# A change to a kernel

A Trainium2 kernel in raw Bass. Each change is traced through the code before it is run; then its result is given, and at the end why.

## The inputs

From the reference program:

~~~python
kernel_name = 'mk_gnn_preln_d2_gnn_r8_27dfb2'
~~~

The reference program's inputs, by name, type and shape:

~~~text
x: float32 [6250, 512]
src: int32 [100000]
dst: int32 [100000]
L0_gnn_W_src: float32 [512, 512]
L0_gnn_b_src: float32 [512]
L0_gnn_W_dst: float32 [512, 512]
L0_gnn_b_dst: float32 [512]
L0_gnn_W_val: float32 [512, 512]
L0_gnn_b_val: float32 [512]
L0_gnn_attn_l: float32 [8, 64]
L0_gnn_attn_r: float32 [8, 64]
L1_gnn_W1: float32 [512, 512]
L1_gnn_b1: float32 [512]
L1_gnn_W2: float32 [512, 512]
L1_gnn_b2: float32 [512]
~~~

## The kernel

This version passes the check below. Parts that the changes do not touch are left out, as marked.

~~~python
import numpy as np
import concourse.bass as bass
from concourse import mybir
from contextlib import ExitStack
F32 = mybir.dt.float32
BF16 = mybir.dt.bfloat16
F16 = mybir.dt.float16
I32 = mybir.dt.int32
ALU = mybir.AluOpType
ACT = mybir.ActivationFunctionType
AX = mybir.AxisListType
ds = bass.ds
P = 128
N, E, D, H = 6250, 100000, 512, 8
F = D // H
KC = D // P
TILES = -(-N // P)
NP = TILES * P
LAST = N - (TILES - 1) * P
J = -(-E // P)
# ... lines 21 to 23 left out
SUMS = 8
HOTS = 8
AW = D + H
# ... lines 27 to 35 left out
CUT = Cut(2)
CHUNK_BLOCKS = -(-J // P)
UNITS = J // 2
RING = (6, 12)
SIXTH = -(-2 ** 16 // 6)
TWELFTH = -(-2 ** 16 // 12)
GE = CUT.edges
GROUPS = CUT.groups
SP = CUT.steps
# ... lines 45 to 51 stand in the diff
WORD = 1023
MSGS = 3
PAIRS = 3
WB = 12
ROW = 391
# ... lines 57 to 67 left out
NA = -(-TILES // KT)
# ... lines 69 to 79 left out
SETTLED = UNITS
# ... lines 81 to 83 left out
class Step:
    def __init__(self, k, j, count, inner, turn=None):
        self.k, self.j, self.count, self.inner, self.turn = k, j, count, inner, turn
    def live(self, lag=0):
        return self.inner or 0 <= self.k - lag < self.count
    def past(self, n, lag=0):
        return self.inner or self.k - lag >= n
def pipelined(eng, count, unroll, lag, body, tail=0):
    lo = -(-(lag + unroll) // unroll) * unroll
    hi = lo + (count - tail - lo) // unroll * unroll
    for k in range(lo):
        body(Step(k, k % unroll, count, False, k // unroll))
    if hi > lo:
        with eng.Fori(0, (hi - lo) // unroll) as i:
            for j in range(unroll):
                body(Step(i * unroll + (lo + j), j, count, True, i + lo // unroll))
    for k in range(max(lo, hi), count + lag):
        body(Step(k, k % unroll, count, False, k // unroll))
def build(nc, x, src, dst, W_src, b_src, W_dst, b_dst, W_val, b_val, attn_l, attn_r, W1, b1, W2, b2, out):
    ctx = ExitStack()
    with ctx:
        def sb(name, shape, dt=F32):
            return ctx.enter_context(nc.sbuf_tensor(name, shape, dt))
        def ps(name, shape):
            return ctx.enter_context(nc.psum_tensor(name, shape, F32))
        def sem(name):
            return ctx.enter_context(nc.semaphore(name))
# ... lines 111 to 127 left out
        big = sb("big", [P, TILES * AW])
        edge = sb("edge", [P, 2 * J * H])
# ... lines 130 to 133 left out
        bias = sb("bias", [P, D])
# ... lines 135 to 138 left out
        iota = sb("iota", [P, P])
# ... lines 140 to 146 left out
        tile0 = sb("tile0", [P, CUT.blocks])
# ... lines 148 to 155 left out
        twoc = sb("twoc", [P, 1])
        eler_hots = sb("eler_hots", [P, TILES * 2 * H])
        src_flat = sb("src_flat", [P, SP + SP // 2 + SP], I32)
        need_i = sb("need_i", [P, CUT.blocks], I32)
# ... lines 160 to 166 stand in the diff
        ind = sb("ind", [P, TILES])
        small = sb("small", [P, 8, TILES])
        er_idx = sb("er_idx", [P, TILES], I32)
        zeros = sb("zeros", [P, ZW])[:, :]
        need_row = src_flat[0:1, 0:SP // 2]
        slot_row = [src_flat[0:1, SP // 2 + n * SP:SP // 2 + (n + 1) * SP] for n in range(2)]
# ... lines 173 to 177 left out
        hots = sb("hots", [P, HOTS * 2 * P])
        el = edge[:, 0:J * H].rearrange("p (j h) -> p j h", h=H)
        top = edge[:, J * H:2 * J * H].rearrange("p (j h) -> p j h", h=H)
        w_step = edge[:, 0:SP * 2 * H].rearrange("p (w q) -> p w q", q=2 * H)
        w_rows = edge[:, SP * 2 * H:SP * 2 * H + 2 * GE * H].rearrange("p (b n) -> p b n", b=2)
        w_row_of = [w_rows[:, b, :] if b < 2 else None for b in range(CUT.blocks)]
        msgs = edge[:, SP * 2 * H:SP * 2 * H + MSGS * 2 * AW].rearrange("p (m c n) -> p m c n", m=MSGS, n=AW)
        gcn_ring = edge[:, 0:2 * RING[1] * D].rearrange("p (s n) -> p s n", n=D)
        xr_ring = edge[:, 0:XR * D].rearrange("p (s n) -> p s n", n=D)
# ... lines 187 to 192 stand in the diff
        iota_i = small[:, 4:7, :].rearrange("p s t -> p (s t)")[:, 0:P].bitcast(I32)
        W_src_sb = wmat[:, :, 0:D]
        rows = rows_w[:, :, 0:D]
        setup = edge[:, J * H + J:J * H + J + (KC + 4) * D].rearrange("p (s n) -> p s n", n=D)
# ... lines 197 to 199 left out
        seek_ring = edge[:, J * H + J:J * H + J + 2 * SEEK * ROW].bitcast(I32).rearrange("p (s n) -> p s n", n=ROW)
# ... lines 201 to 274 left out
        agg_ps = sum_ps + half_ps
        w_ps = [bank[:, 0:WB * 2 * H].rearrange("p (w q) -> p w q", q=2 * H) for bank in (sum_ps[3], half_ps[3])]
        ends_kept, tabs_kept, tabs_in, chunks_in = map(sem, ("ends_kept", "tabs_kept", "tabs_in", "chunks_in"))
        pad_set, const_set, ident_set, edges_kept, fold_in, edges_in, dst_in = map(sem, (
            "pad_set", "const_set", "ident_set", "edges_kept", "fold_in", "edges_in", "dst_in"))
        firsts_in = sem("firsts_in")
        borders_in, bval_in = sem("borders_in"), sem("bval_in")
        dve_setup, folded = sem("dve_setup"), sem("folded")
        x_in = [sem(f"x_in{c}") for c in range(TILES // XL + 1)]
        stat_set, ln_set, std_set, h_set, h_turned, hT_set, eler_set, eler_sum = map(sem, (
            "stat_set", "ln_set", "std_set", "h_set", "h_turned", "hT_set", "eler_set", "eler_sum"))
        ht_in = x_in[0:HT]
        far_dist, far_set = sem("far_dist"), sem("far_set")
        er_kept, er_first_in, w_placed_odd = map(sem, ("er_kept", "er_first_in", "w_placed_odd"))
        el_kept, er_zeroed, v_sum, v_set, step_of_set = map(sem, (
            "el_kept", "er_zeroed", "v_sum", "v_set", "step_of_set"))
        wval_in, fold_loads = fold_in, 6
        v_kept = [sem("v_kept0"), sem("v_kept1")]
        el_in = [sem("el_in0"), sem("el_in1")]
        stepdst_in = sem("stepdst_in")
        er_in, w_kept = map(sem, ("er_in", "w_kept"))
        er_scattered = [sem("er_scattered0"), sem("er_scattered1")]
        w_in = [sem(f"w_in{k}") for k in range(CUT.blocks)]
        dve_prep, pe_prep, er_idx_set, w_exp = map(sem, ("dve_prep", "pe_prep", "er_idx_set", "w_exp"))
        lasts_in, counted, elerT_set, eler_turned = map(sem, ("lasts_in", "counted", "elerT_set", "eler_turned"))
        seek_in = [sem("seek_in0"), sem("seek_in1")]
        w_turned, w_placed, big_zeroed = map(sem, ("w_turned", "w_placed", "big_zeroed"))
        low_kept, src_hot_set, el_summed, a_hot_set, el_masked, el_picked = map(sem, (
# ... lines 303 to 317 stand in the diff
        xb_set, w_ps_set, msg_set = sem("xb_set"), sem("w_ps_set"), sem("msg_set")
        rden_set, xr_scaled, x1_set, x1_stat, x1_var, x1_std, x1_rstd, x1_nmr = map(sem, (
            "rden_set", "xr_scaled", "x1_set", "x1_stat", "x1_var", "x1_std", "x1_rstd", "x1_nmr"))
        xr_in, xr_before = low_in, [low_before[n] + 16 * len(range(n, PCOLS // Q, XR)) for n in range(XR)]
        x1_kept = [sem("x1_kept0"), sem("x1_kept1")]
        mids = []
        for n in ("gcn1", "gcn2"):
            mids.append(dict(
                w_in=sem(f"{n}_w_in"), y_set=sem(f"{n}_y_set"), h_set=sem(f"{n}_h_set"), turned=sem(f"{n}_turned"),
                hT_set=sem(f"{n}_hT_set"), summed=sem(f"{n}_summed"), tab_set=sem(f"{n}_tab_set"),
                seeded=sem(f"{n}_seeded"), kept=[sem(f"{n}_kept0"), sem(f"{n}_kept1")]))
        b_in = [sem("b1_in"), sem("b2_in")]
        b_added, relu_set, out_set = map(sem, ("b_added", "relu_set", "out_set"))
        x1_in = x_in + [sem(f"x1_in{n}") for n in range(len(x_in), OS)]
        x1_before = [16 + low_before[n] if n < HT else 16 if n < len(x_in) else 0 for n in range(OS)]
        x1_early_in, out_kept = sem("x1_early_in"), sem("out_kept")
# ... lines 334 to 346 left out
        waits_passed = {eng: sem(f"waits_passed_{eng}") for eng in ("pool", "dve")}
        def wait_alone(name, eng, which, value):
            eng.wait_ge(which, value)
            eng.sem_inc(waits_passed[name], 1)
# ... lines 351 to 356 left out
        def _(dve):
# ... lines 358 to 361 left out
            def issue(ins):
                prep[0] += 1
                ins.then_inc(dve_prep, 1)
# ... lines 365 to 566 left out
            def pick(s):
# ... lines 568 to 579 left out
                if s.live(2):
# ... lines 581 to 583 left out
                    dve.tensor_tensor(picked[:, par, :, :, :],
                                      sum_ps[(s.j - 2) % 4][:, 0:Q * NA * H].rearrange("p (q h a) -> p q h a", q=Q, h=H),
                                      a_hot[:, par, :, :].unsqueeze(2).to_broadcast([P, Q, H, NA]),
                                      ALU.mult).then_inc(el_masked, 1)
                if s.live(3):
                    g, par = s.k - 3, (s.j - 3) % 2
                    dve.wait_ge(el_masked, g + 1)
                    dve.tensor_reduce(edge[:, ds(g * (Q * H), Q * H)].rearrange("p (q h) -> p q h", h=H),
                                      picked[:, par, :, :, :], AX.X, ALU.add).then_inc(el_picked, 1)
            pipelined(dve, PCOLS // Q, 4, 3, pick)
            dve.wait_ge(el_picked, PCOLS // Q)
            def carries(local, back):
# ... lines 596 to 606 left out
                if back:
                    did(dve.tensor_tensor_scan(carry_row[:, 2, 0:P][:, ::-1], carry_row[:, 1, 0:P][:, ::-1],
                                               carry_row[:, 0, 0:P][:, ::-1], -BIG, ALU.add, ALU.max))
                else:
                    did(dve.tensor_tensor_scan(carry_row[:, 2, 1:P + 1], carry_row[:, 1, 0:P],
                                               carry_row[:, 0, 0:P], -BIG, ALU.add, ALU.max))
# ... lines 613 to 616 left out
                for h in range(H):
                    issue(dve.scalar_tensor_tensor(top[:, :, h], pen_tail if back else pen_head, carry[:, h:h + 1],
                                                   top[:, :, h], ALU.add, ALU.max))
                settle()
            turns = [("dst", b) for b in range(0, CUT.blocks, 2)] + [("src", b) for b in range(0, CHUNK_BLOCKS, 4)]
            def to_turn(i):
                side, b = turns[i]
                if side == "dst":
                    if b == 0:
# ... lines 626 to 632 stand in the diff
                    n = min(4, CHUNK_BLOCKS - b) * P
                    issue(dve.tensor_copy(b_f[:, i % 2, 0:n], src_i_of[:, b * P:b * P + n]))
                marks[f"block{i}"] = prep[0]
            def take_turned(i):
                side, b = turns[i]
                turned()
                if side == "dst":
                    got = tr[i % 2][:, :].rearrange("p (b c w) -> p b w c", b=2, c=2)
# ... lines 641 to 647 stand in the diff
            for i in range(2):
                to_turn(i)
            dve.wait_ge(er_in, 16)
            dve.wait_ge(er_first_in, 16)
            for h in range(H):
                issue(dve.tensor_tensor_scan(top[:, :, h], cont[:, 0:J], er[:, :, h], carry[:, h:h + 1], ALU.mult, ALU.add))
# ... lines 654 to 659 left out
            def scores(at):
                did(dve.tensor_tensor(el[:, at, :], el[:, at, :], top[:, at, :], ALU.add))
                did(dve.scalar_tensor_tensor(el[:, at, :], el[:, at, :], SLOPE, el[:, at, :], ALU.mult, ALU.max))
# ... lines 663 to 689 left out
            for b in range(CUT.blocks):
                n_w = min(P, SP - b * P)
                for q in range(4):
                    i = 4 * b + q
                    if i % 2 == 0:
                        dve.wait_ge(w_turned, i + 1)
                        dve.tensor_copy(w_step[:, b * P:b * P + n_w, 4 * q:4 * q + 4],
                                        tr[0][:, :].rearrange("p (q w) -> p w q", q=4)[:, 0:n_w, :]).then_inc(w_placed, 1)
# ... lines 698 to 700 left out
            def load_offs(k):
                return nc.values_load_multi_w_load_instructions(
                    slot_i[0:1, ds(k, OFFS)], engines=(mybir.EngineType.DVE,), min_val=0,
                    max_val=(TILES - 1) * AW, skip_runtime_bounds_check_because="clamped when the table is made")[1]
            def aggregate_weighted(a):
                offs, need, slot = [None], [None], [None]
                def step(s):
                    if s.j % OFFS == 0:
                        if s.live():
                            _, need[0] = nc.values_load_multi_w_load_instructions(
                                need_row[:, ds(s.turn * WB + s.j // 2, OFFS // 2)],
                                engines=(mybir.EngineType.DVE,), min_val=1, max_val=UNITS,
                                skip_runtime_bounds_check_because="clamped when the table is made")
                            _, slot[0] = nc.values_load_multi_w_load_instructions(
                                slot_row[0][:, ds(s.k, OFFS)], engines=(mybir.EngineType.DVE,), min_val=0,
                                max_val=(RING[0] - 1) * 2 * AW, skip_runtime_bounds_check_because="masked when the table is made")
                        offs[0] = load_offs(s.k)
                    if s.live():
                        weights = w_ps[s.j // WB][:, s.j % WB, :].rearrange("p (c h) -> p c h", c=2)
                        if s.j % WB == 0:
                            dve.wait_ge(w_ps_set, s.turn * 2 + (s.j // WB + 1))
                        if s.j % 2 == 0:
                            dve.wait_ge(a["rows_ready"], need[0][s.j % OFFS // 2] & WORD)
                        got = rows_wmat[:, ds(slot[0][s.j % OFFS], 2 * AW)].rearrange("p (c n) -> p c n", c=2)
                        dve.tensor_tensor(msgs[:, s.j % MSGS, :, 0:D].rearrange("p c (h f) -> p c h f", f=F),
                                          got[:, :, 0:D].rearrange("p c (h f) -> p c h f", f=F),
                                          weights.unsqueeze(3).to_broadcast([P, 2, H, F]), ALU.mult).then_inc(msg_set, 1)
                    if s.live(LAG):
                        w, bank = s.k - LAG, (s.j - LAG) % PAIRS
                        dve.wait_ge(a["step_sum"], w + 1)
                        if s.past(1, LAG):
                            dve.wait_ge(a["acc_added"], 2 * w)
                        o = offs[0][s.j % OFFS]
                        for half, bank_ps in enumerate((sum_ps[bank], half_ps[bank])):
                            part = big[:, ds(o + half * (AW // 2), AW // 2)]
# ... lines 736 to 755 stand in the diff
            def bank_out(m, s, lag):
                if s.live(lag):
                    t, par = s.k - lag, (s.j - lag) % 2
                    dve.wait_ge(m["turned"], t + 1)
                    if s.past(2, lag):
# ... lines 761 to 763 left out
            dve.wait_ge(agg[0]["acc_added"], 2 * SP)
            den = big[:, :].rearrange("p (t n) -> p t n", n=AW)[:, :, D:AW]
# ... lines 766 to 771 left out
            def begin_tile(s):
                t = s.k
                a_t = acc(t).rearrange("p (h f) -> p h f", f=F)
                dve.tensor_tensor(a_t, a_t, rden[:, t, :].unsqueeze(2).to_broadcast([P, H, F]),
                                  ALU.mult).then_inc(xr_scaled, 1)
                dve.wait_ge(xr_in[s.j], (t - s.j) * (16 // XR) + (16 + xr_before[s.j]))
                dve.scalar_tensor_tensor(xr_ring[:, s.j, :], bias[:, :], ind[:, ds(t, 1)], xr_ring[:, s.j, :],
                                         ALU.mult, ALU.add).then_inc(xb_set, 1)
# ... lines 780 to 784 left out
            def tile_scale(t, par, reused):
# ... lines 786 to 790 left out
                dve.tensor_scalar(nmr[:, par:par + 1], mv[:, par, 0:1], rstd[:, par:par + 1], -1.0,
                                  ALU.mult, ALU.mult).then_inc(x1_nmr, 1)
# ... lines 793 to 812 left out
            dve.wait_ge(agg[1]["acc_added"], SP)
            def between(s):
                if s.live():
                    t = s.k
                    dve.scalar_tensor_tensor(acc(t), acc(t), dinv[:, ds(t, 1)], bias[:, :],
                                             ALU.mult, ALU.add).then_inc(mids[1]["y_set"], 1)
                bank_out(mids[1], s, 2)
                if s.live(4):
                    t = s.k - 4
                    dve.wait_ge(mids[1]["seeded"], t + 1)
                    dve.scalar_tensor_tensor(acc(t), b2_row, small[:, 6, ds(t, 1)], acc(t),
                                             ALU.mult, ALU.add).then_inc(b_added, 1)
            dve.wait_ge(b_in[1], 16)
            pipelined(dve, TILES, 2, 4, between)
            dve.wait_ge(b_added, TILES)
            def rectify(t):
                dve.tensor_scalar(acc(t), acc(t), dinv[:, t:t + 1], 0.0, ALU.mult, ALU.max).then_inc(relu_set, 1)
            def add_x1(t):
                if t == 0:
                    dve.wait_ge(x1_early_in, 16 * EARLY_X1)
                if t >= EARLY_X1:
                    n, turn = (t - EARLY_X1) % OS, (t - EARLY_X1) // OS
                    dve.wait_ge(x1_in[n], 16 * turn + (16 + x1_before[n]))
                dve.wait_ge(relu_set, t + 1)
                dve.tensor_tensor(acc(t), acc(t), x1_buffer(t), ALU.add).then_inc(out_set, 1)
            def settled(k):
                t = k - LAG - SETTLED
                if 0 <= t - 1 < TILES:
                    add_x1(t - 1)
                if 0 <= t < TILES:
# ... lines 843 to 849 stand in the diff
                          x[c * XL * P:(c + 1) * XL * P, :].rearrange("(t p) d -> p t d", p=P)).then_inc(x_in[c], 16)
        @block.sync
        def _(sp):
            with nc.allow_non_contiguous_dma(reason="last dst of every row of the search"):
# ... lines 854 to 879 left out
            sp.dma_start(bias[:, :], on_all(b_val)).then_inc(bval_in, 16)
# ... lines 881 to 902 left out
            sp.dma_start(er_tab[0:EP, :].rearrange("(p j) h -> p (j h)", j=J).rearrange("p (r n) -> p r n", n=ZW),
                         zeros.unsqueeze(1).to_broadcast([P, J * H // ZW, ZW])).then_inc(er_zeroed, 16)
# ... lines 905 to 916 left out
            for bank, lo, n, rows_in in low_blocks():
                sp.dma_start(by_block[0:rows_in, lo:lo + n, :], low_T[0:rows_in, lo:lo + n, :]).then_inc(low_kept, 16)
            sp.wait_ge(low_kept, 16 * len(low_blocks()))
            def load_tabs():
                sp.wait_ge(ends_kept, 16)
                sp.wait_ge(tabs_kept, 48)
                sp.dma_start(ends_row[:, 0:UNITS], ends_tab).then_inc(tabs_in, 16)
                for n in range(2):
                    sp.dma_start(slot_row[n], slot_tab[n].rearrange("b p -> (b p)")[0:SP].rearrange(
                        "(a n) -> a n", a=1)).then_inc(tabs_in, 16)
                with nc.allow_non_contiguous_dma(reason="the count of every second step"):
# ... lines 928 to 937 stand in the diff
                    sp.wait_ge(far_dist, s.k - 3)
                if not s.inner and s.k == ER_LOAD:
                    all_landed(sp, er_scattered, TILES)
                    sp.dma_start(er.rearrange("p j h -> p (j h)"),
                                 er_tab[0:EP, :].rearrange("(p j) h -> p (j h)", j=J)).then_inc(er_in, 16)
                sp.dma_start(low_all[:, s.j, :], low_tab[ds(s.k * Q, Q), :].rearrange("q n -> (q n)").rearrange(
                    "(a n) -> a n", a=1).broadcast_to([P, Q * P])).then_inc(low_in[s.j], 16)
            pipelined(sp, PCOLS // Q, 4, 0, load_low, tail=PCOLS // Q - ER_LOAD)
            with nc.allow_non_contiguous_dma(reason="one step of the tables per partition"):
# ... lines 947 to 952 left out
            for half, at in enumerate(halves):
                at = slice(at.start * H, at.stop * H)
                sp.wait_ge(w_exp, half + 1)
                sp.dma_start(by_part[:, at], edge[:, at]).then_inc(w_kept, 16)
            sp.wait_ge(tabs_in, 64)
            count_rows(agg[0])
            sp.wait_ge(msg_set, SP)
            sp.wait_ge(agg[0]["onehot_set"], SP)
            def load_xr(t, slot):
                sp.dma_start(xr_ring[:, slot, :], x[ds(t * P, P), :]).then_inc(xr_in[slot], 16)
# ... lines 963 to 967 left out
            def keep_table(m, tab, s, lag):
                if s.live(lag):
                    t, par = s.k - lag, (s.j - lag) % 2
                    sp.wait_ge(m["tab_set"], t + 1)
                    sp.dma_start(tab[ds(t * P, P), :], rows[:, 6 + par, :]).then_inc(m["kept"][par], 16)
# ... lines 973 to 1002 left out
        def _(pool):
# ... lines 1004 to 1040 left out
            def collect_dst():
                pool.wait_ge(dve_prep, marks["gidx"])
                for b in range(CUT.blocks):
                    pool.indirect_dma_start(dst_i_of[:, b, :], None, dst_rows,
                                            bass.IndirectOffsetOnAxis(ap=gidx[:, b:b + 1], axis=0)).then_inc(stepdst_in, 16)
            pool.wait_ge(el_kept, 16)
            pool.wait_ge(edges_in, 16)
            def collect(lo, hi):
                for n in range(lo, hi):
# ... lines 1050 to 1052 left out
                    pool.indirect_dma_start(el[:, at, :], None, el_tab, bass.IndirectOffsetOnAxis(
                        ap=src_flat[:, at:at + 1], axis=0)).then_inc(el_in[n // AHEAD % 2], 16)
# ... lines 1055 to 1065 left out
            pool.indirect_dma_start(carry[:, :], None, er_node, bass.IndirectOffsetOnAxis(
                ap=dst_i[:, 0:1], axis=0)).then_inc(er_first_in, 16)
            collect(EARLY, GCOLS)
            pool.wait_ge(dve_prep, marks["carry_in"][0])
            pool.memset(big[:, ringed + W_EXTRA:], 0.0).then_inc(big_zeroed, 1)
            pool.wait_ge(w_kept, 32)
            for b in range(CUT.blocks):
                pool.indirect_dma_start(w_row_of[b], None, w_tab,
                                        bass.IndirectOffsetOnAxis(ap=gidx[:, b:b + 1], axis=0)).then_inc(w_in[b], 16)
            def gather(tab, a, ring, done):
                units, ends = a["units"], None
                for g in range(UNITS):
                    u, past = g % units, g - units
                    if past >= 0:
                        if past % ENDS == 0:
# ... lines 1081 to 1092 stand in the diff
            gather(v_tab, agg[0], gat_ring, msg_set)
            def residual(s):
                if s.live():
                    t = s.k
                    wait_alone("pool", pool, xr_scaled, t + 1)
                    wait_alone("pool", pool, xb_set, t + 1)
                    pool.tensor_tensor(acc(t), acc(t), xr_ring[:, s.j, :], ALU.add).then_inc(x1_set, 1)
            pipelined(pool, TILES, XR, 0, residual)
            pool.wait_ge(x1_set, TILES)
            all_kept(pool, mids[0]["kept"])
            gather(h2_tab, agg[1], gcn_ring, agg[1]["step_sum"])
            all_kept(pool, mids[1]["kept"])
            gather(h3_tab, agg[2], gcn_ring, agg[2]["step_sum"])
        @block.scalar
        def _(act):
# ... lines 1108 to 1111 left out
            def load_ht(t, slot):
                act.dma_start(ht_ring[:, slot, :], ht_tab[ds(t, 1), :, :].rearrange("a p n -> p (a n)")).then_inc(ht_in[slot], 16)
            def deviations(n, at):
                act.wait_ge(ln_set, 9 * n + 7)
                act.activation(ln[:, 3, at], ln[:, 1, at], ACT.Sqrt, bias=epsc[:, 0:1]).then_inc(std_set, 1)
                act.wait_ge(ln_set, 9 * n + 9)
            deviations(0, slice(GROUPED[0], GROUPED[1]))
            for k in range(TILES + 6):
# ... lines 1120 to 1122 left out
                if k < TILES:
# ... lines 1124 to 1126 left out
                    act.activation(rows[:, 2 + t % 2, :], first(t), ACT.Relu,
                                   bias=ln[:, 1, t:t + 1], scale=ln[:, 2, t:t + 1]).then_inc(h_set, 1)
# ... lines 1129 to 1147 left out
            def value(s):
# ... lines 1149 to 1156 left out
                act.dma_start(v_tab[ds(t * P, P), :], rows[:, par, :]).then_inc(v_kept[par], 16)
            pipelined(act, V1, HT, 0, value)
            act.wait_ge(dve_prep, marks["hist"])
            act.activation(small[:, 6, :], hist[:, :], ACT.Sqrt, bias=twoc[:, 0:1]).then_inc(std_set, 1)
            def far(s):
                g, par = s.k, s.j % 2
                act.wait_ge(low_in[s.j], (g - s.j) * 4 + (16 + low_before[s.j]))
                act.activation(src_far[:, par, :], low_all[:, s.j, :], ACT.Abs, bias=far_id[:, 0:1]).then_inc(far_dist, 1)
# ... lines 1165 to 1167 left out
                act.activation(src_hot[:, par, KT - 1, :], src_far[:, par, :], ACT.Relu,
                               bias=ones[:, 0:1], scale=-1.0).then_inc(far_set, 1)
# ... lines 1170 to 1174 left out
            def place_odd(n):
                b, lo = divmod(n, 2)
                n_w, q = min(P, SP - b * P), 2 * lo + 1
# ... lines 1178 to 1181 left out
                act.activation(w_step[:, b * P:b * P + n_w, 4 * q:4 * q + 4],
                               tr[1][:, :].rearrange("p (q w) -> p w q", q=4)[:, 0:n_w, :], ACT.Copy).then_inc(w_placed_odd, 1)
# ... lines 1184 to 1189 left out
                        place_odd(n)
                if t < TILES:
                    value(Step(t, t % HT, TILES, False))
            def weights_out(n, b):
# ... lines 1194 to 1227 stand in the diff
            def table_out(m, s, lag):
                if s.live(lag):
                    t, par = s.k - lag, (s.j - lag) % 2
                    act.wait_ge(m["summed"], t + 1)
                    if s.past(2, lag):
                        act.wait_ge(m["kept"][par], slot_total(t - 2, par))
                    act.activation(rows[:, 6 + par, :], mm[par][:, :], ACT.Copy).then_inc(m["tab_set"], 1)
                    if m is mids[0]:
                        act.wait_ge(x1_kept[par], slot_total(t, par))
                    act.activation(acc(t), mm[par][:, :], ACT.Copy, scale=2.0).then_inc(m["seeded"], 1)
            def normalized(t, par, reused):
# ... lines 1239 to 1241 left out
                act.activation(rows[:, 2 + par, :], acc(t), ACT.Relu,
                               bias=nmr[:, par:par + 1], scale=rstd[:, par:par + 1]).then_inc(mids[0]["h_set"], 1)
            def residual(s):
                first_tiles = not s.inner and s.k < SHORT + 2
                if s.live(1):
                    t, par = s.k - 1, (s.j - 1) % 2
                    act.wait_ge(x1_var, t + 1)
                    act.activation(std[:, par:par + 1], mv[:, par, 1:2], ACT.Sqrt,
                                   bias=eps_deg[:, ds(t, 1)], scale=deg[:, ds(t, 1)]).then_inc(x1_std, 1)
                if first_tiles and 1 <= s.k <= SHORT:
                    normalized(s.k - 1, (s.k - 1) % 2, s.k >= 3)
                if s.live(2) and not (first_tiles and s.k - 2 < SHORT):
# ... lines 1254 to 1260 stand in the diff
                    act.wait_ge(mids[1]["y_set"], t + 1)
                    if s.past(2, 1):
                        act.wait_ge(mids[1]["turned"], t - 1)
                    act.activation(rows[:, 2 + par, :], acc(t), ACT.Relu,
                                   scale=dinv[:, ds(t, 1)]).then_inc(mids[1]["h_set"], 1)
                table_out(mids[1], s, 3)
            pipelined(act, TILES, 2, 3, between)
            def out_and_x1(t):
                act.wait_ge(out_set, t + 1)
                n = min(P, N - t * P)
                act.dma_start(out[t * P:t * P + n, :], acc(t)[0:n, :]).then_inc(out_kept, 16)
                ahead = t + EARLY_X1
                if ahead < TILES:
                    n, turn = t % OS, t // OS
# ... lines 1275 to 1287 stand in the diff
            pe.wait_ge(dve_prep, marks["lasts"])
            pe.matmul(hist_ps[:, 0:ROWS - 1], ones[0:1, :], lasts, start=True, stop=True).then_inc(pe_prep, 1)
            def turn(bank, slot, done):
                for k in range(KC):
                    last = nc.tensor.transpose(bank[:, k * P:(k + 1) * P], rows[:, slot, k * P:(k + 1) * P], ident[:, :])
                last.then_inc(done, 1)
            def product(bank, slot, rhs, done):
                for k in range(KC):
                    last = nc.tensor.matmul(bank, rows[:, slot, k * P:(k + 1) * P], rhs(k), start=(k == 0), stop=(k == KC - 1))
                last.then_inc(done, 1)
            for k in range(TILES + 8):
                if k < TILES:
# ... lines 1300 to 1303 left out
                    turn(tr[t % 2], 2 + t % 2, h_turned)
                if 1 <= k <= TILES:
# ... lines 1306 to 1312 left out
                    for kc in range(KC):
                        last = pe.matmul(sm[q % 2][0:2 * H, n * P:(n + 1) * P], wmat[:, kc, D:D + 2 * H],
                                         ht_out(t % HT)[:, kc * P:(kc + 1) * P], start=(kc == 0), stop=(kc == KC - 1))
                    last.then_inc(eler_sum, 1)
                if k >= 8 and k % 4 == 0:
                    q = k // 4 - 2
                    pe.wait_ge(elerT_set, q + 1)
                    for t in range(4 * q, min(4 * q + 4, TILES)):
                        at = t % (D // (2 * H)) * 2 * H
                        last = pe.transpose(mm[t // (D // (2 * H))][:, at:at + 2 * H], elerT[:, q % 2, t % 4 * P:(t % 4 + 1) * P],
                                            ident[0:2 * H, 0:2 * H])
                    last.then_inc(eler_turned, 1)
            def value(s):
# ... lines 1326 to 1329 left out
                for k in range(KC):
                    last = pe.matmul(sm[par][:, :], ht_ring[:, s.j, k * P:(k + 1) * P], wmat[:, k, 0:D],
# ... lines 1332 to 1346 left out
            for bank, lo, n, rows_in in low_blocks():
                for b in range(n):
                    at = (lo + b) * P
                    last = pe.transpose(bank[0:rows_in, b * P:(b + 1) * P], low_f[:, at:at + rows_in], ident[:, :])
# ... lines 1351 to 1353 left out
            for v in range(2):
                for g in range(blocks):
                    last = pe.matmul(tr[0][:, v * blocks + g:v * blocks + g + 1], g_row[:, v, g * P:(g + 1) * P],
# ... lines 1357 to 1360 left out
            for b in range(blocks):
                for g in range(blocks):
                    last = pe.matmul(tr[1][:, 2 * b:2 * b + 2], g_from[:, g, b * P:(b + 1) * P], g_val[:, g, :],
# ... lines 1364 to 1367 left out
            for b in range(blocks):
                last = pe.matmul(mm[0][0:1, b * P:(b + 1) * P], stepcols[:, 5, b:b + 1], ident[:, :], start=True, stop=True)
# ... lines 1370 to 1372 left out
            def pick(s):
                g, par, bank = s.k, s.j % 2, s.j
# ... lines 1375 to 1378 left out
                for q in range(Q):
                    for kt in range(KT):
                        for part in range(3):
                            last = pe.matmul(sum_ps[bank][:, q * NA * H:(q + 1) * NA * H],
# ... lines 1383 to 1386 left out
            def turn_blocks(lo):
                turns = [4] * (CUT.blocks // 2) + [min(4, CHUNK_BLOCKS - b) for b in range(0, CHUNK_BLOCKS, 4)]
                for i in range(lo, lo + 2):
                    pe.wait_ge(dve_prep, marks[f"block{i}"])
                    for k in range(turns[i]):
                        last = pe.transpose(tr[i % 2][:, k * P:(k + 1) * P], b_f[:, i % 2, k * P:(k + 1) * P], ident[:, :])
# ... lines 1393 to 1396 left out
            def turn_weights(n):
# ... lines 1398 to 1401 left out
                for q in (2 * lo, 2 * lo + 1):
# ... lines 1403 to 1405 left out
                    for k in range(4):
                        c, h = divmod(4 * q + k, H)
                        last = pe.transpose(tr[i % 2][:, k * P:(k + 1) * P], halves[:, c, h, :], ident[:, :])
                    last.then_inc(w_turned, 1)
            for n in range(2):
                values(V_AT[n] - values_done[0])
                pe.wait_ge(dve_prep, marks["ends"][n])
                for i in range(2):
                    last = pe.transpose(misc[0:H, i * P:(i + 1) * P], tail_st[:, i, :], ident[:, :])
                last.then_inc(pe_prep, 1)
# ... lines 1416 to 1421 left out
            def aggregate_weighted(a):
                def step(s):
                    w, bank = s.k, s.j % PAIRS
                    pe.wait_ge(a["onehot_set"], w + 1)
                    pe.wait_ge(msg_set, w + 1)
                    if s.past(PAIRS):
                        pe.wait_ge(a["acc_added"], 2 * (w - PAIRS + 1))
                    for n in range(2):
                        for bank_ps, lo, hi in ((sum_ps[bank], 0, AW // 2), (half_ps[bank], AW // 2, AW)):
                            last = pe.matmul(bank_ps[:, 0:hi - lo], onehot[:, s.j % HOTS, n, :], msgs[:, s.j % MSGS, n, lo:hi],
                                             start=(n == 0), stop=(n == 1))
# ... lines 1433 to 1458 stand in the diff
            def dense_layer(m, lag):
                pe.wait_ge(m["w_in"], 16)
                def step(s):
                    if s.live(lag):
                        t, par = s.k - lag, (s.j - lag) % 2
                        pe.wait_ge(m["h_set"], t + 1)
                        if s.past(2, lag):
                            pe.wait_ge(m["hT_set"], t - 1)
                        turn(tr[par], 2 + par, m["turned"])
                    if s.live(lag + 1):
                        t, par = s.k - lag - 1, (s.j - lag - 1) % 2
                        pe.wait_ge(m["hT_set"], t + 1)
                        if s.past(2, lag + 1):
                            pe.wait_ge(m["seeded"], t - 1)
                        product(mm[par][:, :], 4 + par, lambda k: wmat[:, k, 0:D], m["summed"])
                pipelined(pe, TILES, 2, lag + 1, step)
            dense_layer(mids[0], 0)
            pe.wait_ge(tabs_in, 64)
            aggregate(agg[1])
# ... lines 1478 to 1493 left out
~~~

## The check

Each version is built for the chip and then run in the instruction-level simulator with its race detector on. The run must end, and the outputs must be finite and agree with the reference within bounds. A version can fail by a data race, a semaphore race, a deadlock, NaN or inf, wrong values, a read of memory that it has not written, or a refusal by the build. The simulator fills memory that was never written with NaN and refuses most reads of bytes that still belong to an earlier tile.

## Change 1, to the kernel above

~~~diff
--- before.py
+++ after.py
@@ -45,7 +45,7 @@
 XL = 8
 OS = 8
 EARLY_X1 = 12
-OUT_LAG = 8
+GROUP = 4
 ENDS = 16
 LAG = 2
 OFFS = 8
@@ -160,7 +160,7 @@
         slotcol_i = [sb(f"slotcol_i_{name}", [P, CUT.blocks], I32) for name in ("gat", "gcn")]
         ends_row = sb("ends_row", [1, UNITS + 1], I32)
         src_group = sb("src_group", [P, J], I32)
-        ndrel = sb("ndrel", [P, 2 * SP])
+        drel = sb("drel", [P, 2 * SP])
         slot_i = sb("slot_i", [1, 8 + CUT.blocks * P], I32)
         hist = sb("hist", [P, TILES])
         dinv = sb("dinv", [P, TILES])
@@ -187,6 +187,7 @@
         rden = edge[:, SP * 2 * H + 2 * GE * H:SP * 2 * H + 2 * GE * H + TILES * H].rearrange("p (t h) -> p t h", h=H)
         eler = eler_hots[:, :].rearrange("p (t q) -> p t q", q=2 * H)
         onehot = hots[:, :].rearrange("p (b c n) -> p b c n", b=HOTS, c=2)
+        group_hots = hots[:, :].rearrange("p (g e n) -> p g e n", g=HOTS // GROUP, n=P)
         dist = eler_hots[:, 0:4 * P].rearrange("p (b c n) -> p b c n", b=2, c=2)
         stat = big[:, TILES * D:TILES * (D + 6)].rearrange("p (t s) -> p t s", s=6)
         ln = small[:, 0:4, :]
@@ -303,15 +304,16 @@
             "low_kept", "src_hot_set", "el_summed", "a_hot_set", "el_masked", "el_picked"))
         low_in = [sem(f"low_in{b}") for b in range(4)]
         ht_kept, low_before = low_in, [16 * len(range(n, TILES, HT)) for n in range(HT)]
-        gcn_rows_in = [sem(f"gcn_rows_in{u}") for u in range(RING[1])]
+        gcn_rows_in = [sem(f"gcn_rows_in{u}") for u in range(RING[1] // 2)]
         gat_rows_in = [sem(f"gat_rows_in{u}") for u in range(RING[0])]
         agg = []
         for n, (name, c) in enumerate((("gat", 0), ("gcn1", 1), ("gcn2", 1))):
             units = RING[c]
             agg.append(dict(
-                weighted=c == 0, units=units,
+                units=units, told=1 + c,
                 rows_in=(gat_rows_in, gcn_rows_in)[c],
-                rows_before=[32 * (n == 2) * len(range(u, UNITS, units)) for u in range(units)],
+                rows_before=[32 * (n == 2) * sum(1 for g in range(UNITS) if g % units // 2 == u) for u in range(units // 2)]
+                if c else [0] * units,
                 rows_ready=sem(f"{name}_rows_ready"),
                 dist_set=sem(f"{name}_dist_set"), onehot_set=sem(f"{name}_onehot_set"),
                 step_sum=sem(f"{name}_step_sum"), acc_added=sem(f"{name}_acc_added")))
@@ -626,7 +628,7 @@
                         dve.wait_ge(stepdst_in, 16 * CUT.blocks)
                     for k in range(2):
                         issue(dve.tensor_scalar(b_f[:, i % 2, k * GE:(k + 1) * GE], dst_i_of[:, b + k, :],
-                                                tile0[:, b + k:b + k + 1], -1.0, ALU.subtract, ALU.mult))
+                                                tile0[:, b + k:b + k + 1], None, ALU.subtract))
                 else:
                     if b == 0:
                         dve.wait_ge(chunks_in, 32)
@@ -641,7 +643,7 @@
                     for k in range(2):
                         n_w = min(P, SP - (b + k) * P)
                         at = slice((b + k) * P * 2, ((b + k) * P + n_w) * 2)
-                        issue(dve.tensor_copy(ndrel[:, at].rearrange("p (w c) -> p w c", c=2), got[:, k, 0:n_w, :]))
+                        issue(dve.tensor_copy(drel[:, at].rearrange("p (w c) -> p w c", c=2), got[:, k, 0:n_w, :]))
                 else:
                     n = min(D, J - b * P)
                     issue(dve.tensor_copy(src_group[:, b * P:b * P + n], tr[i % 2][:, 0:n]))
@@ -736,20 +738,27 @@
                             dve.tensor_tensor(part, part, bank_ps[:, 0:AW // 2], ALU.add).then_inc(a["acc_added"], 1)
                 pipelined(dve, SP, 2 * WB, LAG, step)
             def aggregate(a, settled):
-                offs = [None]
-                def step(s):
-                    if s.j % OFFS == 0:
-                        offs[0] = load_offs(s.k)
-                    if s.live(LAG):
-                        w, bank = s.k - LAG, (s.j - LAG) % SUMS
-                        dve.wait_ge(a["step_sum"], w + 1)
-                        if s.past(1, LAG):
-                            dve.wait_ge(a["acc_added"], w)
-                        o = offs[0][s.j % OFFS]
-                        dve.tensor_tensor(big[:, ds(o, D)], big[:, ds(o, D)], agg_ps[bank][:, :], ALU.add).then_inc(a["acc_added"], 1)
-                    if settled and not s.inner and s.k < SP:
-                        settled(s.k)
-                pipelined(dve, SP, OFFS, LAG, step, tail=(SP - SETTLED) * bool(settled))
+                offs = None
+                def compare(q):
+                    dve.tensor_tensor(group_hots[:, q % 2, :, :], iota[:, :].unsqueeze(1).to_broadcast([P, 2 * GROUP, P]),
+                                      drel[:, q * 2 * GROUP:(q + 1) * 2 * GROUP].unsqueeze(2).to_broadcast([P, 2 * GROUP, P]),
+                                      ALU.is_equal).then_inc(a["onehot_set"], 1)
+                compare(0)
+                compare(1)
+                for w in range(SP):
+                    q, bank = w // GROUP, w % SUMS
+                    if w % OFFS == 0:
+                        offs = load_offs(LAG + w)
+                    if w % GROUP == 0:
+                        dve.wait_ge(a["step_sum"], w + GROUP)
+                    if w:
+                        dve.wait_ge(a["acc_added"], w)
+                    o = offs[w % OFFS]
+                    dve.tensor_tensor(big[:, ds(o, D)], big[:, ds(o, D)], agg_ps[bank][:, :], ALU.add).then_inc(a["acc_added"], 1)
+                    if w % GROUP == GROUP - 1 and (q + 2) * GROUP < SP:
+                        compare(q + 2)
+                    if settled:
+                        settled(w + LAG)
             dve.wait_ge(tabs_in, 64)
             dve.wait_ge(big_zeroed, 1)
             aggregate_weighted(agg[0])
@@ -843,7 +852,7 @@
                     rectify(t)
             aggregate(agg[2], settled)
             dve.wait_ge(agg[2]["acc_added"], SP)
-            for k in range(SP, SETTLED + LAG + TILES + 1):
+            for k in range(SP + LAG, SETTLED + LAG + TILES + 1):
                 settled(k)
         def load_x(eng, c):
             eng.dma_start(big[:, c * XL * D:(c + 1) * XL * D].rearrange("p (t d) -> p t d", d=D),
@@ -928,10 +937,10 @@
                     sp.dma_start(need_row, need_tab.rearrange("b p -> (b p)")[0:SP].rearrange(
                         "(a n two) -> a n two", a=1, two=2)[:, :, 1]).then_inc(tabs_in, 16)
             def count_rows(a):
-                for g in range(UNITS):
-                    u = g % a["units"]
-                    sp.wait_ge(a["rows_in"][u], a["rows_before"][u] + g // a["units"] * 32 + 32)
-                    sp.sem_inc(a["rows_ready"], 1)
+                for g in range(0, UNITS, a["told"]):
+                    u, told = g % a["units"] // a["told"], min(a["told"], UNITS - g)
+                    sp.wait_ge(a["rows_in"][u], a["rows_before"][u] + 32 * (g // a["units"] * a["told"] + told))
+                    sp.sem_inc(a["rows_ready"], told)
             def load_low(s):
                 if s.past(4):
                     sp.wait_ge(src_hot_set, (s.k - 3) * (KT - 1))
@@ -1081,12 +1090,14 @@
                             _, ends = nc.values_load_multi_w_load_instructions(
                                 ends_row[:, past:min(past + ENDS, UNITS - units)], engines=(mybir.EngineType.Pool,),
                                 min_val=1, max_val=SP, skip_runtime_bounds_check_because="clamped when the table is made")
-                        wait_alone("pool", pool, done, ends[past % ENDS] & WORD)
+                        if past % a["told"] == 0:
+                            freed = min(past % ENDS + a["told"], len(ends)) - 1
+                            wait_alone("pool", pool, done, ends[freed] & WORD)
                     for c in range(2):
                         n = 2 * g + c
                         pool.indirect_dma_start(
                             ring[:, 2 * u + c, :], None, tab,
-                            bass.IndirectOffsetOnAxis(ap=src_group[:, n:n + 1], axis=0)).then_inc(a["rows_in"][u], 16)
+                            bass.IndirectOffsetOnAxis(ap=src_group[:, n:n + 1], axis=0)).then_inc(a["rows_in"][u // a["told"]], 16)
             pool.wait_ge(tabs_in, 64)
             pool.wait_ge(dve_prep, marks["tables"])
             all_kept(pool, v_kept)
@@ -1194,34 +1205,27 @@
                 at = ds(n * WB, WB) if isinstance(n, int) and n * WB + WB <= SP or not isinstance(n, int) else slice(n * WB, SP)
                 n_w = WB if not isinstance(n, int) else min(WB, SP - n * WB)
                 act.activation(w_ps[b][:, 0:n_w, :], w_step[:, at, :], ACT.Copy).then_inc(w_ps_set, 1)
-            def make_onehots(a, settled=None):
+            def make_onehots(a):
                 def step(s):
                     n = s.k
-                    reuse = MSGS if a["weighted"] else HOTS
                     if s.past(2):
                         act.wait_ge(a["onehot_set"], n - 1)
                     for c in range(2):
                         act.activation(dist[:, s.j % 2, c, :], iota[:, :], ACT.Abs,
-                                       bias=ndrel[:, ds(n * 2 + c, 1)]).then_inc(a["dist_set"], 1)
+                                       bias=drel[:, ds(n * 2 + c, 1)], scale=-1.0).then_inc(a["dist_set"], 1)
                     act.wait_ge(a["dist_set"], 2 * n + 2)
-                    if s.past(reuse):
-                        act.wait_ge(a["step_sum"], n - reuse + 1)
-                    if a["weighted"]:
-                        act.activation(msgs[:, s.j % MSGS, :, D:AW], w_step[:, ds(n, 1), :].rearrange("p w (c h) -> p (w c) h", c=2),
-                                       ACT.Copy)
+                    if s.past(MSGS):
+                        act.wait_ge(a["step_sum"], n - MSGS + 1)
+                    act.activation(msgs[:, s.j % MSGS, :, D:AW], w_step[:, ds(n, 1), :].rearrange("p w (c h) -> p (w c) h", c=2),
+                                   ACT.Copy)
                     act.activation(onehot[:, s.j % HOTS, :, :], dist[:, s.j % 2, :, :], ACT.Relu,
                                    bias=ones[:, 0:1], scale=-1.0).then_inc(a["onehot_set"], 1)
-                    if a["weighted"] and s.j % WB == 2:
+                    if s.j % WB == 2:
                         half = s.j // WB
                         batch = s.turn * 2 + (half + 1)
                         if s.inner or batch * WB < SP:
                             weights_out(batch, (half + 1) % 2)
-                    if settled and not s.inner:
-                        settled(n)
-                if a["weighted"]:
-                    pipelined(act, SP, 2 * WB, 0, step, tail=2 * WB)
-                else:
-                    pipelined(act, SP, HOTS, 0, step, tail=(SP - SETTLED) * bool(settled))
+                pipelined(act, SP, 2 * WB, 0, step, tail=2 * WB)
             all_placed(act)
             weights_out(0, 0)
             make_onehots(agg[0])
@@ -1254,7 +1258,6 @@
                     normalized(s.k - 2, s.j % 2, s.past(2, 2))
                 table_out(mids[0], s, 4)
             pipelined(act, TILES, 2, 4, residual)
-            make_onehots(agg[1])
             def between(s):
                 if s.live(1):
                     t, par = s.k - 1, (s.j - 1) % 2
@@ -1275,13 +1278,8 @@
                     if turn:
                         act.wait_ge(x1_in[n], 16 * turn + x1_before[n])
                     act.dma_start(x1_buffer(ahead), x1_tab[ahead * P:(ahead + 1) * P, :]).then_inc(x1_in[n], 16)
-            def settled(k):
-                t = k - SETTLED - OUT_LAG
-                if 0 <= t < TILES:
-                    out_and_x1(t)
-            make_onehots(agg[2], settled)
-            for k in range(SP, SETTLED + OUT_LAG + TILES):
-                settled(k)
+            for t in range(TILES):
+                out_and_x1(t)
         @block.tensor
         def _(pe):
             pe.wait_ge(ident_set, 2)
@@ -1433,26 +1431,24 @@
                     last.then_inc(a["step_sum"], 1)
                 pipelined(pe, SP, HOTS * PAIRS, 0, step)
             def aggregate(a):
-                need, slot = [None], [None]
-                def step(s):
-                    w, bank = s.k, s.j % SUMS
-                    if s.j == 0:
-                        _, need[0] = nc.values_load_multi_w_load_instructions(
-                            need_row[:, ds(s.turn * (OFFS // 2), OFFS // 2)], engines=(mybir.EngineType.PE,),
+                for w in range(SP):
+                    q, bank = w // GROUP, w % SUMS
+                    if w % OFFS == 0:
+                        _, need = nc.values_load_multi_w_load_instructions(
+                            need_row[:, w // 2:(w + OFFS) // 2], engines=(mybir.EngineType.PE,),
                             min_val=1, max_val=UNITS, skip_runtime_bounds_check_because="clamped when the table is made")
-                        _, slot[0] = nc.values_load_multi_w_load_instructions(
-                            slot_row[1][:, ds(w, OFFS)], engines=(mybir.EngineType.PE,), min_val=0,
+                        _, slot = nc.values_load_multi_w_load_instructions(
+                            slot_row[1][:, w:w + OFFS], engines=(mybir.EngineType.PE,), min_val=0,
                             max_val=(RING[1] - 1) * 2 * D, skip_runtime_bounds_check_because="masked when the table is made")
-                    if s.j % 2 == 0:
-                        pe.wait_ge(a["rows_ready"], need[0][s.j // 2] & WORD)
-                    pe.wait_ge(a["onehot_set"], w + 1)
-                    if s.past(SUMS):
-                        pe.wait_ge(a["acc_added"], w - SUMS + 1)
+                    if w % GROUP == 0:
+                        pe.wait_ge(a["rows_ready"], need[(w % OFFS + GROUP) // 2 - 1] & WORD)
+                        pe.wait_ge(a["onehot_set"], q + 1)
+                        if q >= 2:
+                            pe.wait_ge(a["acc_added"], (q - 1) * GROUP)
                     for n in range(2):
-                        last = pe.matmul(agg_ps[bank][:, :], onehot[:, s.j % HOTS, n, :], edge[:, ds(slot[0][s.j] + n * D, D)],
-                                         start=(n == 0), stop=(n == 1))
+                        last = pe.matmul(agg_ps[bank][:, :], group_hots[:, q % 2, w % GROUP * 2 + n, :],
+                                         edge[:, ds(slot[w % OFFS] + n * D, D)], start=(n == 0), stop=(n == 1))
                     last.then_inc(a["step_sum"], 1)
-                pipelined(pe, SP, OFFS, 0, step)
             all_placed(pe)
             pe.wait_ge(v_set, TILES)
             aggregate_weighted(agg[0])
~~~

### Trace

1. The hunks in order.
- Constants: `OUT_LAG` goes, `GROUP = 4` comes.
- `ndrel` becomes `drel`, same shape. `group_hots` is a second view of `hots`.
- `gcn_rows_in` shrinks to 6 semaphores. `told` and a new `rows_before` appear, and `weighted` goes.
- `b_f` receives `dst - tile0` without the negation, and the copy goes to `drel`.
- DVE `aggregate` is unrolled and builds one-hots with `is_equal`. The range of the `settled` tail moves.
- `count_rows` and `gather` work in pairs for the GCN layers.
- ACT `make_onehots` serves only agg[0], and its calls for agg[1] and agg[2] go. Output DMAs become a plain loop.
- PE `aggregate` is unrolled, with waits once per four steps.

2. Sign. For agg[0] the new value is |-iota + drel|, the same as |iota - drel|, then relu(1 - dist). For agg[1] and agg[2], `is_equal` of iota with drel gives 1 exactly where the integer distance is 0. The sign is changed in the producer and in both consumers. The producer still has one DVE op, with an int32 input and a [P,1] scalar.

3. Shapes. `hots` has 8*2*128 = 2048 columns, so `group_hots` is [P, 2, 8, 128]. `compare(q)` reads drel columns 8q..8q+7. PE reads element `w % 4 * 2 + n`, which is column 8q + 2(w%4) + n = 2w + n. Both DVE inputs are fp32 SBUF operands starting at partition 0, with one fp32 output, so the operation is legal and has no quadrant mismatch.

4. Is a half of `group_hots` overwritten too early? Half q%2 is rewritten by `compare(q + 2)` after DVE's `wait_ge(step_sum, w + GROUP)` for group q. For q=0 that is step_sum 4, so PE has finished reading half 0. At the start of agg[1], DVE has already waited for `agg[0]["acc_added"]` 2*SP, which follows every agg[0] matmul and therefore every ACT one-hot. agg[2] starts after acc_added SP of agg[1]. Closed.

5. PSUM banks. Group q uses banks 4(q%2)..+3, last used by group q-2, whose final step is 4(q-1)-1. PE waits `acc_added >= (q - 1) * GROUP`: q=2 waits 4 and q=3 waits 8. DVE reads one half of the banks while PE writes the other. No collision inside the loop.

6. Offsets. Formerly, step w took offset position w + LAG. Now `load_offs(LAG + w)` at w=0 reads positions 2..9 and `offs[w % 8]` picks w+2; at w=8 it reads 10..17. These are the same entries. `need_row[w//2 : (w+8)//2]` has four entries. Group w%8=0 uses need[1] (steps 2,3), and w%8=4 uses need[3] (steps 6,7). Each is the last pair of its group.

7. Group tail. If SP were not a multiple of 4, `wait_ge(step_sum, w + GROUP)` would never be met. `Cut` is left out. UNITS=391 and TILES=49 give at most 439 unit-tile steps, and the former eight-wide `slot_row` loads with a static k read whole blocks at the tail. That suggests SP=440, a multiple of 8.

8. Paired row counts. Sem u gets 32 per unit. g=0 waits 64 on sem 0, g=12 waits 32*(2+2)=128, and g=390 has u=3, told=1 and waits 32*(64+1)=2080. The units with g%12 in {6,7} number 65, which matches. For agg[2], `rows_before` for u=3 is 2080, and the other five are 2112 (66 units). Can a later round help an earlier wait? Pool issues pair g+12 only after `ends[past+1]` steps. Those steps need rows_ready covering the pair, which SP increments only after its wait. The increments are therefore ordered.

9. Freeing. At past=0 the index is 1, and at past=14 it is 15. At past=378 the loaded block holds 368..378, len 11, and the index is min(12,11)-1=10, its last entry. For the weighted layer told=1 reproduces `past % ENDS`. Both slots of a pair are released before either is gathered.

10. Can the coarser waits lock up? Let U be the unit of step 4q. Group q needs at most U+3, and its pair may extend to U+4. The pair (U+3, U+4) waits for `ends` of U-8, a unit finished before group q. The 12-unit ring has room. DVE's one-hot q+2 depends only on group q, and PE's banks for q+2 depend only on adds of group q. No cycle appears.

11. Tail of `settled`. The add of w is followed by `settled(w + LAG)`, so t = w - 391, as before. The loop covers k=2..441 at SP=440 and the remainder covers k=442, which gives add_x1(48). ACT `out_and_x1(t)` waits `out_set` t+1, and the buffer refills keep their waits. DVE needs early x1 loads, or loads that ACT starts after earlier outputs, so no circular wait arises.

12. What left ACT with `make_onehots(agg[1])`? The old `onehot_set` came after ACT's last `table_out`, including the `seeded` activation that reads `mm[par]` and writes `acc(t)`. Now `onehot_set` comes from DVE. Pool's `all_kept(mids[0]["kept"])` covers ACT only through the last `tab_set` read, not the seed after it. The last seed (t=48) must be ordered before PE reuses its bank and before DVE adds to acc(48). PE's printed `dense_layer` waits reach only t-1, so the deciding DVE lines before `aggregate(agg[1], ...)` are left out. A wait on mids[0] `seeded` there would close both accesses.

13. For agg[2], DVE `between` waits `seeded` t+1 for every tile and then `b_added` TILES before `compare(0)`. That closes it in print. ACT's `between` after the removed call waits `y_set`, itself after agg[1] acc_added SP, so rows and banks of the first layer are free.

14. The iota read is new on this path for DVE. ACT used iota throughout agg[0], whose completion DVE has observed, so its bytes are written. `drel` is DVE's own earlier output, produced before the aggregation.

15. Counts, slots, signs and group waits agree. The riskiest access is the last ACT seed from PSUM against agg[1]'s first matmuls and adds. The similar layer carries an explicit `seeded` wait, and nothing printed shows one missing here. The forecast is a pass, with a data race as the main alternative.

Verdict before the run: it passes the check (chance of passing: 66 in 100).

### Result

The version failed with a data race.

~~~text
RaceCondition: Single-core race (core 0)
READ(big) without proper synchronization with prior op WRITE(big) which is DVE instruction #4519, but this READ is only synchronized with DVE instructions through #4518.
Prior Instruction I-11747 : DVE TensorTensor out=[dt.float32@big_set:R[DVE_tmp_11750][[25480, 128], [1, 512]]] in=[dt.float32@big_set:R[DVE_tmp_11750][[25480, 128], [1, 512]], dt.float32@misc_set:[[512, 128], [1, 512]]] op=AluOpType.add  update:S[gcn2_acc_added]++1
Current Instruction I-11755 : DVE TensorScalarPtr out=[dt.float32@big_set+24960:[[25480, 128], [1, 512]]] in=[dt.float32@big_set+24960:[[25480, 128], [1, 512]], dt.float32@dinv_set+48:[[49, 128], [1, 1]], 0] op0=AluOpType.mult reverse0=False op1=AluOpType.max reverse1=False apply_transpose=False is_tensor_scalar_addr=False is_scalar_tensor_tensor=False is_tensor_tensor_scan=False negate_second_output=False  update:S[relu_set]++1
~~~

## Trying a fix

The READ is `rectify(48)`: `big_set+24960` is 48 * 520, the start of `acc(48)`. The WRITE, DVE #4519, is an add of agg[2] at a register-held offset; the read is synchronized only through #4518. The new loop waits `acc_added` for w, issues add w, then calls `settled(w + LAG)`, so the newest add is uncovered. With SP = 440, add 439 is followed by `rectify(439 - 391)`, tile 48; that last step likely is padding aimed at the last tile. Formerly calls with k >= SP came only after `wait_ge(agg[2]["acc_added"], SP)`. The unrolling moved k = 440 and 441 before it. A repair must put the last add before the rectification of tile 48. Restoring the split at k = SP does so with the wait already printed. The agg[1] add loop is followed by its own full wait.

~~~diff
--- before.py
+++ after.py
@@ -758,5 +758,5 @@
                     if w % GROUP == GROUP - 1 and (q + 2) * GROUP < SP:
                         compare(q + 2)
-                    if settled:
+                    if settled and w + LAG < SP:
                         settled(w + LAG)
             dve.wait_ge(tabs_in, 64)
@@ -853,5 +853,5 @@
             aggregate(agg[2], settled)
             dve.wait_ge(agg[2]["acc_added"], SP)
-            for k in range(SP + LAG, SETTLED + LAG + TILES + 1):
+            for k in range(SP, SETTLED + LAG + TILES + 1):
                 settled(k)
         def load_x(eng, c):
~~~

In-loop calls now end at k = 439, with `rectify(46)`. Tiles 47 and 48 are rectified after `acc_added` reaches SP, and each k from 2 to 442 still occurs once, so `relu_set` and `out_set` keep their totals. No wait is added and the final adds do not depend on the moved calls, so no new cycle arises. The first run nearly reached the end of agg[2]; the remaining risk is a hidden race in the output and x1 refill loop. Chance of passing: 86 in 100.

The patched version passed the check.

The run confirms that moving k = 440 and 441 behind `dve.wait_ge(agg[2]["acc_added"], SP)` cures the reported race; the patched version was not run on a chip. It gives up the in-loop place of k = 440, which the padding reading does not require to wait. SP = 440 and the target of the last add rest on left-out lines, though the message, which sets an add just before `rectify(48)`, agrees with both. Neither edited line was tested alone. A wait for `acc_added` SP before the in-loop call at k = 441 would also order the reported pair.

## Why change 1 failed

Before the change, `s.k < SP` kept these calls behind the full wait. Chip harm is unclear: that page measured stale reads between consecutive instructions, and one intervening DVE op removed them. `add_x1(47)` intervenes, but the measurement does not guarantee this pair.

The trace in hindsight. Step 11 went wrong. It noted "t = w - 391, as before" and checked which tiles were covered, but not which wait preceded each. Setting the new tail start `SP + LAG` beside the old `SP` would have shown two calls moved ahead of the final wait. k = 440 is harmless if add 438 goes to tile 48; k = 441 meets the last add itself.

Step 8 also miscounts `rows_before`. With 391 = 32 * 12 + 7, semaphores 0 to 2 hold 66 units (2112), 3 holds 65 (2080), and 4 and 5 hold 64 (2048). The code's sum gets this right.

Step 12's open question about the last seed is not a second fault that any run reported. The patched version keeps those lines, so its check raised none there.

To carry over. When a change moves follow-up work from after a final semaphore wait into an unrolled accumulation loop, list for each moved index the latest completion waited for. Check the last iteration especially, where the add just issued may write the very tile being read.
